# A change to a kernel

A Trainium2 kernel in raw Bass. Each change is traced through the code before it is run; then its result is given, and at the end why.

## The inputs

From the reference program:

~~~python
kernel_name = 'mk_early_fusion_d1_tok_img512_r4_66f2b7'
~~~

The reference program's inputs, by name, type and shape:

~~~text
x: float32 [32, 128, 50, 3]
txt: float32 [32, 128, 128]
L0_tok_W0: float32 [3, 64]
L0_tok_as0: float32 [4, 16]
L0_tok_ad0: float32 [4, 16]
L0_tok_bg0: float32 [64]
L0_tok_R0: float32 [3, 64]
L0_tok_g0: float32 [64]
L0_tok_b0: float32 [64]
L0_tok_W1: float32 [64, 128]
L0_tok_as1: float32 [4, 32]
L0_tok_ad1: float32 [4, 32]
L0_tok_bg1: float32 [128]
L0_tok_R1: float32 [64, 128]
L0_tok_g1: float32 [128]
L0_tok_b1: float32 [128]
L0_tok_W2: float32 [128, 64]
L0_tok_as2: float32 [4, 16]
L0_tok_ad2: float32 [4, 16]
L0_tok_bg2: float32 [64]
L0_tok_R2: float32 [128, 64]
L0_tok_g2: float32 [64]
L0_tok_b2: float32 [64]
L0_tok_fpW: float32 [3200, 128]
L0_tok_fpb: float32 [128]
L0_tok_fng: float32 [128]
L0_tok_fnb: float32 [128]
L0_tok_edge_index: int32 [2, 148]
L0_attn_w_k1: float32 [128, 128]
L0_attn_w_k2: float32 [128, 128]
L0_attn_w_v1: float32 [128, 128]
L0_attn_w_v2: float32 [128, 128]
L0_attn_w_q1: float32 [128, 128]
L0_attn_w_q2: float32 [128, 128]
L0_attn_conv_k_w: float32 [128, 1, 4]
L0_attn_conv_k_b: float32 [128]
L0_attn_conv_v_w: float32 [128, 1, 4]
L0_attn_conv_v_b: float32 [128]
L0_attn_conv_q_w: float32 [128, 1, 4]
L0_attn_conv_q_b: float32 [128]
L0_attn_gate_d_w: float32 [128, 128]
L0_attn_gate_d_b: float32 [128]
L0_attn_gate_lr_w: float32 [128, 128]
L0_attn_gate_lr_b: float32 [128]
L0_attn_gate_m_w: float32 [128, 128]
L0_attn_gate_m_b: float32 [128]
L0_attn_w_out: float32 [128, 128]
L0_attn_mem_w1: float32 [256, 128]
L0_attn_mem_w2: float32 [128, 256]
L0_attn_mom1: float32 [256, 128]
L0_attn_mom2: float32 [128, 256]
L0_ffn_router_w: float32 [8, 128]
L0_ffn_w1: float32 [8, 512, 128]
L0_ffn_b1: float32 [8, 512]
L0_ffn_w2: float32 [8, 128, 512]
L0_ffn_b2: float32 [8, 128]
~~~

## The kernel

This version passes the check below. Parts that the changes do not touch are left out, as marked.

~~~python
import math
import numpy as np
import concourse.bass as bass
from concourse import mybir
from contextlib import ExitStack
G, J, DIN = 4096, 50, 3
HEADS = 4
F0, F1, F2 = 64, 128, 64
P = 128
GH = 2
STEPS = G // (P * GH)
J_EDGES = 2 * (J - 1) + J
CJ = 4
NCH = (J + CJ - 1) // CJ
NCOL = CJ * P
JP = NCH * CJ
# ... lines 17 to 31 left out
TOK = GH * 2 * P
SQT = TASKS - (NT0 + 1) // 2
SQP = (NT0 + 1) // 2
E, FF = 8, 512
MT = FF // P
# ... lines 37 to 43 left out
NEG = -3.0e38
# ... lines 45 to 51 left out
def build(nc, A, out):
# ... lines 53 to 55 left out
    with ctx:
# ... lines 57 to 86 left out
        vec = const("vec")
# ... lines 88 to 90 left out
        rw, w1, w2, b2 = late_const("rw"), late_const("w1"), late_const("w2"), late_const("b2")
        iota8 = const("iota8")
        VEC = {n: k for k, n in enumerate(["bg1", "bg2", "g0", "b0", "g1", "b1", "g2", "b2",
                                           "cb", "cw0", "cw1", "cw2", "cw3"])}
        FB1 = len(VEC)
# ... lines 96 to 98 left out
        A0b = sb("A0b", [P, DIN, 8])
# ... lines 100 to 111 left out
        X0 = sb("X0", [P, GH, J, DIN])
        dX0 = sb("dX0", [P, GH, J + 1, DIN])
        N4 = GH * JP * HEADS
        NS = GH * (JP + 2) * 8
# ... lines 116 to 128 left out
        S = R[:, 0:NS12].rearrange("p (a j r) -> p a j r", a=GH, r=SW)
# ... lines 130 to 153 left out
        E0 = X1[:, z0:z0 + 3 * N4].rearrange("p (k a n) -> p k a n", k=3, a=GH)
        S0 = X1[:, z0 + 3 * N4:z0 + 3 * N4 + NS].rearrange("p (a j r) -> p a j r", a=GH, r=8)
        S2 = X1[:, z0 + 3 * N4 + NS:J * P].rearrange("p (a j r) -> p a j r", a=GH, r=8)
# ... lines 157 to 166 left out
        def edge_scores(l):
            if l == 0:
                return E0
# ... lines 170 to 175 left out
        SQ = sb("SQ", [P, SQN, NCOL])
# ... lines 177 to 179 left out
        HOT_D = SQ[0:EH, 0, 2 * J:2 * J + 2 * JP].rearrange("e (t j) -> e t j", t=2)
        CHAIN = SQ[0:J, 2, 0:J]
        CN = R[:, NS12:NS12 + J * JP // 2].bitcast(bf16).rearrange("p (j i) -> p j i", j=J)
        other = sb("other", [P, 1])
        flag = sb("flag", [P, 1], i32)
        g0 = NS12 + J * JP // 2 + 8
        GM, GD, GW, GR = (R[:, g0 + k * N4:g0 + (k + 1) * N4] for k in range(4))
        GK = SQ[:, 0, 2 * P:2 * P + JP]
# ... lines 188 to 190 left out
        GT4 = X1[:, GH * J * 12:GH * J * 12 + J * 12].rearrange("p (j h d) -> p j h d", h=HEADS, d=DIN)
# ... lines 192 to 206 left out
        XT2 = sb("XT2", [P, TOK])
# ... lines 208 to 214 left out
        HD = SQ[:, 2:2 + MT, :]
        banks = ctx.enter_context(nc.psum_tensor("bank", [P, 8, NCOL], fp32))
        bank = [banks[:, i, :] for i in range(8)]
# ... lines 218 to 238 left out
        def pair_out(l, m):
# ... lines 240 to 246 left out
                o = m * NCOL
                return X2[:, :, o:o + joints(m) * P]
            o, e = 2 * m * NCOL, min(2 * (m + 1) * NCOL, J * P)
# ... lines 250 to 256 stand in the diff
        def alpha_bank(l, k):
            return bank[(1, 2, 6, 7)[k] if l == 1 else (1, 2, 3, 4)[k]]
        c_early = sem("c_early")
# ... lines 260 to 263 left out
        seeded = sem("seeded")
        x0_in = sem("x0_in")
# ... lines 266 to 317 left out
        e0_ok = sem("e0_ok")
# ... lines 319 to 323 left out
        pool_link = sem("pool_link")
# ... lines 325 to 341 left out
        hid_ps = sem("hid_ps")
        hid_sb = sem("hid_sb")
# ... lines 344 to 366 left out
        def _(sp):
            for primed in (g_use, y_ok, ho_ok, eo_ps, d_ps, acc_ok, hid_sb, t_ok, stored):
# ... lines 369 to 371 left out
            for gh in range(GH):
                sp.dma_start(X0[:, gh, :, :], A["x"][0, gh]).then_inc(x0_in, 16)
            for name, t in late.items():
                sp.dma_start(t, A[name]).then_inc(c_loaded, 16)
            def next_pose(w):
                sp.wait_ge(y_ok, w + 2)
                for gh in range(GH):
                    sp.dma_start(X0[:, gh, :, :], A["x"][w + 1, gh]).then_inc(x0_in, 16)
# ... lines 380 to 400 left out
            with sp.If(graph == 0):
                next_pose(0)
                iteration(0, False, True)
                for s in range(1, STEPS - 1):
                    iteration(s, True, True)
                iteration(STEPS - 1, True, False)
                store(STEPS - 1)
            with sp.If(graph != 0):
                with sp.Fori(0, STEPS) as s:
                    step_any(s)
            sp.wait_ge(stored, STEPS * 32 + 1)
        @block.gpsimd
        def _(pool):
            TT = nc.gpsimd.tensor_tensor
            LINKS = 7
            links = [0]
            nc.gpsimd.memset(dX0[:], 0.0)
# ... lines 418 to 420 left out
            nc.gpsimd.memset(A2[:], 0.0)
            nc.gpsimd.memset(V2[:], 0.0).then_inc(seeded, 1)
            pool.wait_ge(seeded, 1)
# ... lines 424 to 430 stand in the diff
                links[0] = 0
                pool.wait_ge(x0_in, w * 32 + 32)
                for d in range(DIN):
                    for gh in range(GH):
                        sg, s2 = S0[:, gh, 1:J + 1, :], S2[:, gh, 1:J + 1, :]
                        xd = X0[:, gh, :, d:d + 1].to_broadcast([P, J, 8])
                        ad = A0b[:, d:d + 1, :].to_broadcast([P, J, 8])
                        last = TT(s2 if d else sg, xd, ad, ALU.mult)
                    link(last, w)
                    if d:
                        for gh in range(GH):
                            sg, s2 = S0[:, gh, 1:J + 1, :], S2[:, gh, 1:J + 1, :]
                            last = TT(sg, sg, s2, ALU.add)
                        link(last, w)
                TT(dX0[:, :, 1:J, :].rearrange("p a j d -> p a (j d)"),
                   X0[:, :, 1:J, :].rearrange("p a j d -> p a (j d)"),
                   X0[:, :, 0:J - 1, :].rearrange("p a j d -> p a (j d)"), ALU.subtract)
                nc.gpsimd.memset(S0[:, :, 0, :], 0.0)
                link(nc.gpsimd.memset(S0[:, :, J + 1:, :], 0.0), w)
            def edges_0(w):
                for k, (a, b) in enumerate(((1, 1), (2, 1), (0, 1))):
                    for gh in range(GH):
                        es, ed = S0[:, gh, a:a + JP, 0:4], S0[:, gh, b:b + JP, 4:8]
                        last = TT(E0[:, k, gh, :].rearrange("p (j h) -> p j h", h=4), es, ed, ALU.add)
                link(last, w)
                end = (J - 1) * 4
                before_memset(0)
                nc.gpsimd.memset(E0[:, 1, :, end:end + 4], NEG)
                nc.gpsimd.memset(E0[:, 2, :, 0:4], NEG).then_inc(e0_ok, 1)
            def squares_0(s):
                for n in range(0, NT0, 2):
# ... lines 462 to 466 left out
                    TT(SQ[:, n % SQN, 0:cols].rearrange("p (c t) -> p c t", t=P), z, z, ALU.mult).then_inc(sqp_ok, 1)
            def mean_differences(s, l):
                pool.wait_ge(exp_ok, s * 7 + 3 * l + 1)
                for sign, to in enumerate((2, 0)):
                    for gh in range(GH):
                        own, other = (S[:, gh, k:k + JP, 8:12].rearrange("p (m q) h -> p q m h", q=CJ) for k in (1, to))
                        o = gh * JP * HEADS
                        last = TT(DD[:, sign, o:o + JP * HEADS].rearrange("p (q m h) -> p q m h", q=CJ, h=HEADS),
                                  own, other, ALU.subtract)
                last.then_inc(dd_ok, 1)
            def difference_1(s, c):
# ... lines 478 to 480 left out
                last = TT(DX[:, c % 2, 0:k], X1[:, o + P:o + P + k], X1[:, o:o + k], ALU.subtract)
                if k < n:
                    last = TT(DX[:, c % 2, k:n], X1[:, o + k:o + n], X1[:, o + k:o + n], ALU.subtract)
                last.then_inc(dx_ok, 1)
            def take_behind(s, l, n):
# ... lines 486 to 489 left out
                TT(dst, dst, TQ[:, k % 3, 0:cols], ALU.subtract).then_inc(zs_ok, 1)
# ... lines 491 to 507 left out
            def iteration(s, nxt):
                layer_1(s)
                if nxt:
                    pool.wait_ge(r_ps, s * NPAIR + P0[1] + 1)
                    scores_0(s + 1)
                    edges_0(s + 1)
# ... lines 514 to 521 left out
            def step_any(s):
                squares_0(s)
                query_pads(s)
                pool.wait_ge(fp_ps, s + 1)
                pose_pads(s + 1)
# ... lines 527 to 534 stand in the diff
            with pool.If(graph == 0):
                squares_0(0)
                iteration(0, True)
                for s in range(1, STEPS - 1):
                    iteration(s, True)
                iteration(STEPS - 1, False)
            with pool.If(graph != 0):
                with pool.Fori(0, STEPS) as s:
                    step_any(s)
        @block.tensor
        def _(pe):
            pe.wait_ge(c_early, 16 * NEARLY)
            mm = nc.tensor.matmul
            for d in range(DIN):
                mm(bank[0][:, 8 * d:8 * d + 8], W0T[:, d:d + 1].to_broadcast([F0, P]), abd0[:], start=True, stop=True)
# ... lines 550 to 566 left out
            mm(bank[5][:, 0:1], other[0:J, 0:1].to_broadcast([J, P]), ones[0:J, 0:1], start=True, stop=True).then_inc(odd_ps, 1)
            pe.wait_ge(setup_sb, 2)
            def edge_counts():
                for j in range(J):
                    for t in range(2):
                        last = mm(bank[j // 9][:, j % 9 * JP:(j % 9 + 1) * JP], HOT_S[:, t, j:j + 1].to_broadcast([EH, P]),
# ... lines 573 to 803 left out
            def minus_mean(s, l, n):
# ... lines 805 to 808 left out
                for g in range(GH):
                    t = slice(64 * g, 64 * g + MR)
                    if l == 1 and g == gh:
                        last = mm(bZ[k % 2][:, 0:cols], selm[t, c:c + 1].to_broadcast([MR, P]), MB[0][t, 0:cols],
                                  start=False, stop=True)
                    elif l == 2:
                        last = mm(bZ[k % 2][64 * g:64 * g + 64, 0:cols], selm[t, c:c + 1].to_broadcast([MR, F2]),
# ... lines 816 to 830 left out
            def graph_layer(s, l, tail, moe):
# ... lines 832 to 835 left out
                for n in range(NT[l]):
# ... lines 837 to 857 left out
                    elif n % 4 == 3 and n >= 7 and not (n == 7 and l == 1 and tail):
                        variance(s, l, n // 4 - 1)
                if tail:
                    pe.wait_ge(d_sb, s * AGG + T0[l] - NT0 + NT[l])
                    up(s - 1, e, (0,))
                variance(s, l, BATCHES[l] - 2)
                if tail:
                    pe.wait_ge(t_ok, s * AGG + T0[l] - NT0 + NT[l] + 1)
                    up(s - 1, e, (1,))
                variance(s, l, BATCHES[l] - 1)
                if tail:
                    pe.wait_ge(hid_sb, (s - 1) * E * MT + e * MT + 2)
# ... lines 870 to 872 left out
            def token_logits(t):
                pe.wait_ge(xt_sb, t * 2 + 2)
                for q in range(4):
                    last = mm(bank[5][:, 8 * q:8 * q + 8], XT2[:, q * P:q * P + P], rw[:], start=True, stop=True)
                last.then_inc(lg_ps, 1)
            def up(t, e, units=range(MT)):
                for m in units:
# ... lines 880 to 886 stand in the diff
                    k = e * MT + m
                    pe.wait_ge(hid_sb, t * E * MT + k + 2)
                    for q in range(4):
                        last = mm(b[:, q * P:q * P + P], HD[:, m, q * P:q * P + P], w2[:, k * P:k * P + P],
                                  start=(m == 0 and q == 0), stop=(m == MT - 1), skip_group_check=True)
                if MT - 1 in units:
                    last.then_inc(eo_ps, 1)
            def added(t, e):
                pe.wait_ge(acc_ok, t * E + e + 2)
            def hidden_done(t, e):
                pe.wait_ge(hid_sb, t * E * MT + e * MT + MT + 1)
# ... lines 898 to 911 left out
            def window(w, main, tail, moe):
                t = w - 1
                if main:
# ... lines 915 to 922 left out
                            keep_warm(2 if n == 5 else 5, bank[0])
                            variance(w, 0, n // 4 - 1)
                    variance(w, 0, BATCHES[0] - 1)
# ... lines 926 to 938 stand in the diff
                    rstd_rows(w, 0)
# ... lines 940 to 949 stand in the diff
                    pe.wait_ge(q2_sb, t + 1)
                for m in range(PAIRS[0] + 2) if main else ():
                    if moe and m == 1:
                        down(t - 1, 5, (0, 1))
                        hidden_done(t - 1, 5)
                    if moe and m == 2:
                        down(t - 1, 5, (2, 3))
# ... lines 957 to 961 left out
                        scores(w, 0, (m - 3) // 2)
                    if m == 5 and tail:
                        key_norms(t)
# ... lines 965 to 974 stand in the diff
                                  start=True, stop=True)
                    last.then_inc(nb_ps, 1)
                if main:
# ... lines 978 to 984 left out
                if moe and main:
                    up(t - 1, 6)
                    up(t - 1, 7, (0, 1))
# ... lines 988 to 994 stand in the diff
                        last = mm(bank[0][:], mw2[:, m * P:m * P + P], MH[:, m, :], start=(m == 0), stop=(m == 1))
                    last.then_inc(rt_ps, 1)
# ... lines 997 to 1011 stand in the diff
                        pe.wait_ge(hid_sb, t * E * MT + 1)
                    alpha_parts(w, 1, 0 if moe else 12)
                if moe:
                    down(t - 1, 7, (2, 3))
                if tail and not main:
# ... lines 1017 to 1023 left out
            def experts(t):
                pe.wait_ge(lgm_ok, t + 1)
                for e in range(E):
# ... lines 1027 to 1031 left out
                    up(t, e)
# ... lines 1033 to 1036 left out
                    down(t, e)
            def iteration(s, tail, moe, nxt):
# ... lines 1039 to 1041 left out
                if tail:
                    up(t, 0, (2, 3))
                    down(t, 0, (0,))
# ... lines 1045 to 1047 left out
                if tail:
                    down(t, 0, (1, 2))
                    hidden_done(t, 0)
                pe.wait_ge(rp_ok, s * 3 + 2)
                for m in range(PAIRS[1] + 2):
                    if m == 2 and tail:
                        down(t, 0, (3,))
# ... lines 1055 to 1062 left out
                    if tail and 3 <= m < 7:
                        up(t, 1, (m - 3,))
                    if tail and 7 <= m < 11:
                        down(t, 1, (m - 7,))
# ... lines 1067 to 1071 left out
                if tail:
                    up(t, 2)
                    scores_taken(s, 2)
                    up(t, 3, (0, 1))
                    down(t, 2)
                    expert_bias(t)
                    up(t, 3, (2, 3))
                    pe.wait_ge(f_ok, s * 6 + 4)
                    down(t, 3, (0, 1))
                    hidden_done(t, 3)
                alpha_parts(s, 2, 0 if tail else 30)
                if tail:
                    down(t, 3, (2, 3))
                graph_layer(s, 2, tail, moe)
                variance_rows(s, 2)
                if tail:
                    up(t, 4, (2, 3))
                    down(t, 4, (0, 1))
# ... lines 1090 to 1092 left out
                if tail:
                    down(t, 4, (2,))
                    hidden_done(t, 4)
                pe.wait_ge(rp_ok, s * 3 + 3)
                for m in range(PAIRS[2] + 2):
                    if m == 2:
                        if tail:
                            down(t, 4, (3,))
# ... lines 1101 to 1157 left out
        def _(act):
# ... lines 1159 to 1214 left out
            def gelu(s, l, m):
                act.wait_ge(u_ok, s * NPAIR + P0[l] + m + 1)
                dst = pair_out(l, m)
                A_(dst, dst, ACT.Gelu, bias=v(f"b{l}"), scale=v(f"g{l}")).then_inc(x_ok, 1)
# ... lines 1219 to 1256 left out
            def square_any(s, l, n):
# ... lines 1258 to 1262 left out
                bias = bgc[:, l - 1:l]
                o = c * NCOL
                dst = X2[:, gh, o:o + cols] if l == 1 else X1[:, o:o + cols]
                A_(dst, bZ[k % 2][:, 0:cols], ACT.Identity, bias=bias).then_inc(zs_ok, 1)
                A_(SQ[:, n % SQN, 0:cols], bZ[k % 2][:, 0:cols], ACT.Square, bias=bias).then_inc(sq_ok, 1)
# ... lines 1268 to 1275 left out
            def graph_layer(s, l, tail, moe):
                take_d(s, l, 0)
                for n in range(NT[l] + 3):
# ... lines 1279 to 1284 left out
                    if n == NT[l] + 2 and moe:
                        hidden(s - 1, 0 if l == 1 else 4, (0,))
# ... lines 1287 to 1292 left out
                    if l == 1 and n == 13:
                        A_(carrier[:, 2:3], mhalf[:], ACT.Gelu)
            def attention_norm(t, part):
# ... lines 1296 to 1298 left out
                for k in range(4):
                    if part == 0:
                        last = A_(Xn[:, k, :], HN[:, k, :], ACT.Identity, bias=mv[:, k, 0:1], scale=-1.0)
# ... lines 1302 to 1304 left out
            def token_columns(t):
                act.wait_ge(xt_ps, t * 2 + 2)
                A_(XT2[:], bank[5][:], ACT.Copy, scale=-1.0).then_inc(xt_sb, 1)
# ... lines 1308 to 1311 left out
            def hidden(t, e, units=range(MT)):
                if 0 in units:
                    act.wait_ge(eo_ps, t * E + e + 1)
                if units == (0,) and e in (0, 4):
                    act.wait_ge(v_ps, (t + 1) * NBATCH + B0[2 if e else 1] + BATCHES[2 if e else 1] - 1)
# ... lines 1317 to 1323 stand in the diff
            def key_squares(t):
                act.wait_ge(qd_ok, t + 1)
                A_(QS, QD, ACT.Square).then_inc(cs_ok, 1)
            def window(w, main, tail, moe):
                t = w - 1
                for n in range(NT0) if main else ():
                    take_0(w, n)
                if main:
# ... lines 1332 to 1344 stand in the diff
                    act.wait_ge(q2_ps, t + 1)
# ... lines 1346 to 1352 stand in the diff
                for m in range(PAIRS[0]) if main else ():
                    gelu(w, 0, m)
                    if m == 2 and tail:
                        key_squares(t)
                    if m in (3, 6):
                        score_bank(w, 1, m // 6)
# ... lines 1359 to 1365 stand in the diff
                    for m in range(2):
                        act.wait_ge(mh_ps, t * 2 + m + 1)
                        A_(MH[:, m, :], bank[5 * m][:], ACT.Tanh, scale=0.5).then_inc(mh_th, 1)
                if moe and main:
                    hidden(t - 1, 6)
                if main and tail:
# ... lines 1372 to 1382 stand in the diff
                    attention_norm(t, 0)
                    attention_norm(t, 1)
                    token_columns(t)
                    token_weights(t)
            def experts(t):
                for e in range(E):
                    if e == 2:
                        gate_out(t)
                    hidden(t, e)
            def iteration(s, moe, nxt):
# ... lines 1393 to 1397 left out
                A_(carrier[:, 2:3], mhalf[:], ACT.Gelu)
                if moe:
                    hidden(t, 0, (1, 2, 3))
                rstd_out(s, 1)
                for m in range(PAIRS[1]):
                    gelu(s, 1, m)
                    if moe and 1 <= m < 5:
                        hidden(t, 1, (m - 1,))
# ... lines 1406 to 1408 left out
                if moe:
                    hidden(t, 2)
# ... lines 1411 to 1413 left out
                if moe:
                    hidden(t, 3)
# ... lines 1416 to 1420 left out
                A_(carrier[:, 2:3], mhalf[:], ACT.Gelu)
                if moe:
                    hidden(t, 4, (1, 2, 3))
# ... lines 1424 to 1434 left out
            def step_any(s):
# ... lines 1436 to 1438 left out
                for l in (1, 2):
# ... lines 1440 to 1445 left out
                    A_(carrier[:, 2:3], mhalf[:], ACT.Gelu)
# ... lines 1447 to 1456 left out
            with act.If(graph == 0):
# ... lines 1458 to 1464 left out
                for s in range(1, STEPS - 1):
                    iteration(s, True, True)
                iteration(STEPS - 1, True, False)
                experts(STEPS - 1)
            with act.If(graph != 0):
                softmax_any(0, 0)
                with act.Fori(0, STEPS) as s:
                    step_any(s)
        @block.vector
        def _(dve):
# ... lines 1475 to 1480 stand in the diff
            raw_to = raw0.rearrange("p (g j x r) -> p g j x r", g=GH, j=CJ, x=GH)
            for j in range(CJ):
# ... lines 1483 to 1494 left out
            for k, w in enumerate((W1, W2)):
# ... lines 1496 to 1502 left out
            for k in range(2):
                t = slice(64 * k, 64 * k + MR)
# ... lines 1505 to 1510 stand in the diff
                nc.vector.tensor_copy(A1[r, SW * gh:SW * gh + 8], bank[0][r, 32:40])
                TS(A1[r, SW * gh + 8:SW * gh + SW], MW[r, 0:4], 1.0 / F1, None, ALU.mult)
            nc.vector.tensor_copy(A2[:, 16:24], bank[0][:, 40:48])
            TS(A2[:, 24:28], MW[:, 4:8], 1.0 / F2, None, ALU.mult)
# ... lines 1515 to 1525 left out
            def edge_counts():
                dve.wait_ge(cn_ps, 1)
                for b in range((J + 8) // 9):
                    n = min(9, J - 9 * b)
                    last = nc.vector.tensor_copy(CN[:, 9 * b:9 * b + n, :].rearrange("p j i -> p (j i)"),
                                                 bank[b][:, 0:n * JP])
# ... lines 1532 to 1534 left out
            def link(ins):
                links[0] += 1
                ins.then_inc(dve_link, 1)
                dve.wait_ge(dve_link, start[0] + links[0])
            def write_y(gh, heads12):
                nc.vector.tensor_copy(Y[:, 0:J, gh, 0:12], heads12)
                return nc.vector.tensor_copy(Y[:, 0:J, gh, 12:15], X0[:, gh, :, :])
            def sets(fn, rows16, *tensors):
                for t, (m0, m1) in enumerate(((0, JS), (JS, NCH))):
# ... lines 1544 to 1546 left out
            def edge_sums(l, S):
                Eb = edge_scores(l)
                for k, (a, b) in enumerate(((1, 1), (2, 1), (0, 1))):
                    for gh in range(GH):
                        es, ed = S[:, gh, a:a + JP, 0:4], S[:, gh, b:b + JP, 4:8]
                        last = TT(Eb[:, k, gh, :].rearrange("p (q m h) -> p q m h", q=CJ, h=4),
                                  es.rearrange("p (m q) h -> p q m h", q=CJ),
                                  ed.rearrange("p (m q) h -> p q m h", q=CJ), ALU.add)
                link(last)
                end = ((J - 1) % CJ * NCH + (J - 1) // CJ) * 4
                nc.vector.memset(Eb[:, 1, :, end:end + 4], NEG)
                link(nc.vector.memset(Eb[:, 2, :, 0:4], NEG))
            def exponents(l, Fb, Mx):
                ef = edge_scores(l).rearrange("p k a n -> p (k a n)")
                ff = Fb[:].rearrange("p k n -> p (k n)")
                link(STT(ff, ef, 0.2, ef, ALU.mult, ALU.max))
                link(TT(Mx[:], Fb[:, 0, :], Fb[:, 1, :], ALU.max))
                link(TT(Mx[:], Mx[:], Fb[:, 2, :], ALU.max))
                if l == 0:
                    TT(Fb[:], Fb[:], Mx[:].unsqueeze(1).to_broadcast([P, 3, N4]), ALU.subtract).then_inc(f0_ok, 1)
                else:
                    for k in range(3):
                        TT(Fb[:, k, :], Fb[:, k, :], Mx[:], ALU.subtract).then_inc(f_ok, 1)
            def alphas(s, l, Fb, Mx, Al, parts=range(3)):
# ... lines 1571 to 1586 left out
                if 2 in parts:
                    link(TT(Al[:], Fb[:, 1:3, :], Mx[:].unsqueeze(1).to_broadcast([P, 2, N4]), ALU.mult))
            def split_alphas(s, l):
# ... lines 1590 to 1592 left out
                link(sets(lambda part, al, re: TT(re, al, part(0), ALU.subtract), 16, alf, ref))
                link(sets(lambda part, al, re: nc.vector.tensor_copy(part(1), re), 16, alf, ref))
                sets(lambda part, al, re: TT(part(2), re, part(1), ALU.subtract), 16, alf, ref).then_inc(parts_ok, 1)
            def means(s, l):
                link(TT(Al0f, Al.rearrange("p a n -> p (a n)"), Al0f, ALU.mult))
# ... lines 1598 to 1602 left out
                link(TT(rest, mu, PM[:, :, 0, :], ALU.subtract))
                link(nc.vector.tensor_copy(PM[:, :, 1, :], rest))
                TT(PM[:, :, 2, :], rest, PM[:, :, 1, :], ALU.subtract).then_inc(mu_ok, 1)
# ... lines 1606 to 1614 left out
            def coordinates_0(gh, parts=range(4)):
                def al(k):
                    o = gh * JP * HEADS
                    return Al0[:, k, o:o + J * HEADS].rearrange("p (j h) -> p j h", h=4)\
                        .unsqueeze(3).to_broadcast([P, J, HEADS, DIN])
                def heads(a):
                    return a.unsqueeze(2).to_broadcast([P, J, HEADS, DIN])
# ... lines 1622 to 1632 left out
            def exponents_0(w):
                dve.wait_ge(e0_ok, w + 1)
# ... lines 1635 to 1645 left out
            def attend_any(s, l):
# ... lines 1647 to 1662 left out
                def scores(jp):
# ... lines 1664 to 1666 left out
                    dve.drain()
                    STT(GW, GW, 0.2, GW, ALU.mult, ALU.max)
                    dve.drain()
                    for gh in range(GH):
                        TT(per_gh(GW, gh), per_gh(GW, gh), order(GK.unsqueeze(2).to_broadcast([P, JP, 4])), ALU.add)
                    dve.drain()
                def numerators(jp, again):
                    scores(jp)
                    TT(GW, GW, GM, ALU.subtract).then_inc(ge_in, 1)
# ... lines 1676 to 1678 left out
                    dve.drain()
                nc.vector.memset(GM, NEG)
                nc.vector.memset(GD, 0.0)
                dve.drain()
                with dve.Fori(0, J) as jp:
                    scores(jp)
                    TT(GM, GM, GW, ALU.max)
                    dve.drain()
                with dve.Fori(0, J) as jp:
                    numerators(jp, 0)
                    TT(GD, GD, GW, ALU.add)
                    dve.drain()
                TS(GD, GD, 0.5, None, ALU.max)
                dve.drain()
                nc.vector.reciprocal(GD, GD)
                dve.drain()
                if l == 0:
                    nc.vector.memset(GY.rearrange("p g j r -> p (g j r)"), 0.0)
                    dve.drain()
                    with dve.Fori(0, J) as jp:
                        numerators(jp, 1)
                        TT(GW, GW, GD, ALU.mult)
                        dve.drain()
                        for gh in range(GH):
# ... lines 1703 to 1705 left out
                            dve.drain()
                            TT(GY[:, gh, :, :], GY[:, gh, :, :], GT4.rearrange("p j h d -> p j (h d)"), ALU.add)
                            dve.drain()
# ... lines 1709 to 1726 left out
                def add_source(dst, src, gh, k):
                    h = HG[:, gh, :].unsqueeze(1).to_broadcast([P, k, P])
                    TT(TB[:, 0:k * P].rearrange("p (j g) -> p j g", j=k), src.rearrange("p (j g) -> p j g", j=k), h, ALU.mult)
                    dve.drain()
                    last = TT(dst, dst, TB[:, 0:k * P], ALU.add)
                    dve.drain()
                    return last
                with dve.Fori(0, J) as jp:
                    numerators(jp, 1)
                    TT(GW, GW, GD, ALU.mult)
                    dve.drain()
                    sets(lambda part, al, re: nc.vector.tensor_copy(part(0), al), 8, GW, GR)
                    dve.drain()
                    sets(lambda part, al, re: TT(re, al, part(0), ALU.subtract), 8, GW, GR)
                    dve.drain()
                    sets(lambda part, al, re: nc.vector.tensor_copy(part(1), re), 8, GW, GR)
                    dve.drain()
                    sets(lambda part, al, re: TT(part(2), re, part(1), ALU.subtract), 8, GW, GR).then_inc(g_parts, 1)
# ... lines 1745 to 1789 left out
            def neighbours(s, l, n):
# ... lines 1791 to 1808 left out
                TT(TQ[:, k % 3:4:3 - k % 3, 0:cols], bR[k % 2][:, :, 0:cols], both, ALU.mult).then_inc(t_ok, 1)
# ... lines 1810 to 1817 left out
            def rstd(s, l):
# ... lines 1819 to 1826 left out
                TT(RG[:, :, 2, :], vp, RG[:, :, 1, :], ALU.subtract).then_inc(rg_ok, 1)
                dve.wait_ge(zs_ok, s * TASKS + T0[l] + NT[l])
            def normalise(s, l, m):
# ... lines 1830 to 1842 left out
                TT(dst, dst, b, ALU.mult).then_inc(u_ok, 1)
# ... lines 1844 to 1858 left out
            def pose_token(t):
                dve.wait_ge(fp_ps, t + 1)
                pose = Hf[:].rearrange("p (g h) d -> p g h d", g=GH)[:, :, 0, :]
                def row(k):
                    return rows[:, k * P:k * P + P].unsqueeze(1).to_broadcast([P, GH, P])
# ... lines 1864 to 1867 left out
                for gh in range(GH):
                    h = Hf[:, 2 * gh, :]
                    last = TS(h, h, mv[:, gh, 0:1], rs[:, gh:gh + 1], ALU.subtract, ALU.mult)
                link(last)
                link(TT(pose, pose, row(1), ALU.mult))
# ... lines 1873 to 1875 left out
                for k in range(4):
                    last = TS(Xn[:, k, :], Hf[:, k, :], mv[:, k, 0:1], rs[:, k:k + 1], ALU.subtract, ALU.mult)
                last.then_inc(h_ok, 1)
            def query_silu(t):
                dve.wait_ge(q1_th, t + 1)
                STT(Q1, QD, 1.0, bank[2][:], ALU.add, ALU.mult).then_inc(q1_sb, 1)
            def convolve(t):
# ... lines 1883 to 1885 left out
                link(TS(qd, QC[:, :, 3:3 + 2 * P], v("cw3"), v("cb"), ALU.mult, ALU.add))
                for k in range(3):
                    ins = STT(qd, QC[:, :, k:k + 2 * P], v(f"cw{k}"), qd, ALU.mult, ALU.add)
# ... lines 1889 to 1891 left out
            def conv_silu(t):
                dve.wait_ge(qd_th, t + 1)
                STT(QD, QS, 1.0, QD, ALU.add, ALU.mult).then_inc(qd_ok, 1)
# ... lines 1895 to 1898 left out
            def keys(t):
                dve.wait_ge(nb_ps, t + 1)
                TT(KN, QD, bank[0][:], ALU.mult).then_inc(kn_ok, 1)
            def memory_silu(t):
                for m in range(2):
                    dve.wait_ge(mh_th, t * 2 + m + 1)
                    STT(MH[:, m, :], MH[:, m, :], 1.0, bank[5 * m][:], ALU.add, ALU.mult).then_inc(mh_sb, 1)
# ... lines 1906 to 1910 left out
            def logits(t):
# ... lines 1912 to 1914 left out
                TT(LG[:], lg3, mx4[:].unsqueeze(2).to_broadcast([P, 4, 8]), ALU.subtract).then_inc(lgm_ok, 1)
            def top_two(t, part):
                if part == 0:
# ... lines 1918 to 1920 left out
                    link(TT(PB[:], LG[:], den4[:].unsqueeze(2).to_broadcast([P, 4, 8]), ALU.mult))
                elif part == 1:
# ... lines 1923 to 1926 left out
                elif part == 2:
# ... lines 1928 to 1931 left out
                elif part == 3:
# ... lines 1933 to 1935 left out
                elif part == 4:
                    link(nc.vector.reciprocal(mx4[:], mx4[:]))
                    link(TT(gw[:], top[:, :, 0:2], mx4[:].unsqueeze(2).to_broadcast([P, 4, 2]), ALU.mult))
                else:
                    i3 = iota8[:].rearrange("p (t e) -> p t e", t=4)
                    for k in range(2):
                        g = gate if k == 0 else gtmp
                        link(TT(g[:], i3, tif[:, :, k:k + 1].to_broadcast([P, 4, 8]), ALU.is_equal))
                        link(TT(g[:], g[:], gw[:, :, k:k + 1].to_broadcast([P, 4, 8]), ALU.mult))
                    TT(gate[:], gate[:], gtmp[:], ALU.add).then_inc(gate_ok, 1)
            def add_expert(t, e):
                if e == 0:
                    dve.wait_ge(gate_ok, t + 1)
                    dve.wait_ge(stored, t * 32 + 1)
                dve.wait_ge(eo_ps, t * E + e + 2)
                dve.wait_ge(acc_ok, t * E + e + 1)
                b = bank[expert_bank(e)]
                for k in range(4):
                    last = STT(Ho[:, k, :], b[:, k * P:k * P + P], gate[:, k, e:e + 1], (Ho if e else HN)[:, k, :],
                               ALU.mult, ALU.add)
                last.then_inc(acc_ok, 1)
# ... lines 1957 to 1961 left out
            def window(w, main, tail, moe):
                t = w - 1
                if tail:
                    pose_token(t)
                if main:
# ... lines 1967 to 1975 stand in the diff
                        conv_silu(t)
                    if m == PAIRS[0] - 1 and tail:
                        key_norms(t)
                    if m == PAIRS[0] - 1 and moe:
                        add_expert(t - 1, 5)
                if tail and not main:
# ... lines 1982 to 1985 left out
                if main:
# ... lines 1987 to 1991 left out
                if main and chain[0]:
# ... lines 1993 to 1996 left out
                if moe and main:
                    add_expert(t - 1, 6)
                if tail:
                    attention_out(t)
                if moe and main:
                    add_expert(t - 1, 7)
# ... lines 2003 to 2005 left out
                if tail and not main:
                    if moe:
                        add_expert(t - 1, 6)
                        add_expert(t - 1, 7)
                    logits(t)
            def iteration(s, moe, nxt):
# ... lines 2012 to 2020 left out
                for m in range(PAIRS[1]):
                    normalise(s, 1, m)
                    if moe and m == 1:
                        add_expert(t, 0)
                    if moe and m == 11:
                        add_expert(t, 1)
# ... lines 2027 to 2034 left out
                if moe:
                    add_bias(t)
                    add_expert(t, 2)
                    add_expert(t, 3)
# ... lines 2039 to 2047 left out
                for m in range(PAIRS[2]):
                    normalise(s, 2, m)
                    if moe and m == 1:
                        add_expert(t, 4)
# ... lines 2052 to 2054 left out
            def experts(t):
                for part in range(6):
                    top_two(t, part)
                for e in range(E):
                    if e == 2:
                        add_bias(t)
                    add_expert(t, e)
            def step_any(s):
                links[0] = 0
# ... lines 2064 to 2076 left out
                dve.wait_ge(e0_ok, s + 2)
# ... lines 2078 to 2081 left out
            with dve.If(graph == 0):
# ... lines 2083 to 2088 left out
                for s in range(1, STEPS - 1):
# ... lines 2090 to 2094 left out
            with dve.If(graph != 0):
                edge_counts()
                dve.wait_ge(e0_ok, 1)
# ... lines 2098 to 2193 left out
~~~

## The check

Each version is built for the chip and then run in the instruction-level simulator with its race detector on. The run must end, and the outputs must be finite and agree with the reference within bounds. A version can fail by a data race, a semaphore race, a deadlock, NaN or inf, wrong values, a read of memory that it has not written, or a refusal by the build. The simulator fills memory that was never written with NaN and refuses most reads of bytes that still belong to an earlier tile. The race detector takes semaphore waits and drains, with what follows from them, as order. Queue order serves between TensorE's matmuls and transposes, except in the row-tile case below; on another engine it does not order a compute instruction's write after an earlier compute instruction's read, whatever the distance. It also counts as data races, when nothing orders them, two engines on one PSUM bank and 32-partition quadrant, reads included; two matmuls from different row tiles of one tiling mode into one bank and quadrant; and two Pool instructions in which different Q7 cores both read or both write the same 16 partitions, the cores being counted from each operand's start partition. A wait on an engine's compute instruction covers its earlier compute instructions. Most reads of SBUF or PSUM bytes last written under another tensor's name are refused, padding included.

## Change 1, to the kernel above

~~~diff
--- before.py
+++ after.py
@@ -250,7 +250,9 @@
             return X1[:, o:e]
         def expert_bank(e):
             return (5, 5, 6, 7, 5, 5, 4, 3)[e]
-        def hidden_bank(e, m):
+        def hidden_bank(e, m, t):
+            if e == 6 and isinstance(t, int) and t == STEPS - 2:
+                return bank[6 + m % 2]
             if e in (0, 4):
                 return bank[(0, 2, 1, 2)[m]]
             return bank[{1: (0, 4), 3: (3, 4), 5: (6, 7)}.get(e, (1, 2))[m % 2]]
@@ -424,7 +426,7 @@
             def link(ins, w):
                 links[0] += 1
                 ins.then_inc(pool_link, 1)
-                pool.wait_ge(pool_link, w * LINKS + links[0])
+                pool.wait_ge(pool_link, w * LINKS + (links[0] - LINKS))
             def before_memset(k):
                 TT(spare[:, k:k + 1], mhalf[:], mhalf[:], ALU.add)
             def scores_0(w):
@@ -527,8 +529,6 @@
                 scores_0(s + 1)
                 edges_0(s + 1)
             pool.wait_ge(setup_sb, 2)
-            scores_0(0)
-            edges_0(0)
             pool.wait_ge(flag_ok, 1)
             nc.gpsimd.memset(Y[:].rearrange("p x a r -> p (x a r)"), 1.0).then_inc(y_pad, 1)
             graph = pool.value_load(flag[0:1, 0:1])
@@ -880,7 +880,7 @@
                     k = e * MT + m
                     if m >= 2 or e == 7:
                         pe.wait_ge(hid_sb, t * E * MT + k)
-                    mm(hidden_bank(e, m), w1[:, k * P:k * P + P], XT2[:], start=True, stop=True).then_inc(hid_ps, 1)
+                    mm(hidden_bank(e, m, t), w1[:, k * P:k * P + P], XT2[:], start=True, stop=True).then_inc(hid_ps, 1)
             def down(t, e, units=range(MT)):
                 b = bank[expert_bank(e)]
                 for m in units:
@@ -926,13 +926,18 @@
                     if moe:
                         up(t - 1, 5, (0,))
                     variance_rows(w, 0)
+                if moe and not main:
+                    up(t - 1, 5)
+                    down(t - 1, 5)
                 if tail:
                     pe.wait_ge(h_ok, t + 1)
                     columns_of(Xn, bank[1])
                     pe.wait_ge(xt_sb, t * 2 + 1)
                     mm(bank[2][:], wq1[:], XT[:], start=True, stop=True).then_inc(q1_ps, 1)
-                if moe:
-                    up(t - 1, 5, (1,) if main else (0, 1))
+                if moe and main:
+                    up(t - 1, 5, (1,))
+                elif moe:
+                    up(t - 1, 6, (0, 1))
                 if main:
                     if not moe:
                         keep_warm(8, bank[3])
@@ -940,10 +945,10 @@
                 if tail:
                     pe.wait_ge(q1_sb, t + 1)
                     mm(bank[1][:], wq2[:], Q1, start=True, stop=True).then_inc(q2_ps, 1)
-                if moe:
+                if moe and main:
                     up(t - 1, 5, (2, 3))
-                    if not main:
-                        down(t - 1, 5)
+                elif moe:
+                    up(t - 1, 6, (2, 3))
                 if main:
                     pe.wait_ge(rp_ok, w * 3 + 1)
                 if tail:
@@ -965,10 +970,10 @@
                 if tail:
                     if not main:
                         if moe:
-                            up(t - 1, 6, (0, 1))
+                            down(t - 1, 6)
                         key_norms(t)
                         if moe:
-                            up(t - 1, 6, (2, 3))
+                            up(t - 1, 7, (0, 1))
                     pe.wait_ge(nr_ok, t + 1)
                     for q in range(4):
                         last = mm(bank[0][:, q * P:q * P + P], rs[:, q:q + 1].to_broadcast([P, P]), ident,
@@ -988,7 +993,7 @@
                     scores_taken(w, 1)
                     down(t - 1, 6)
                 elif moe:
-                    down(t - 1, 6, (0, 1))
+                    up(t - 1, 7, (2, 3))
                 if tail:
                     pe.wait_ge(mh_sb, t * 2 + 2)
                     for m in range(2):
@@ -997,15 +1002,13 @@
                 if moe and main:
                     up(t - 1, 7, (2, 3))
                 elif moe:
-                    down(t - 1, 6, (2, 3))
+                    down(t - 1, 7, (0, 1))
                 if tail:
                     pe.wait_ge(rt_sb, t + 1)
                     for q in range(4):
                         last = mm(bank[5][:, q * P:q * P + P], RT[:, q * P:q * P + P], wout[:], start=True, stop=True)
                     last.then_inc(o_ps, 1)
-                if moe and not main:
-                    up(t - 1, 7)
-                if moe:
+                if moe and main:
                     down(t - 1, 7, (0, 1))
                 if main and tail:
                     if moe:
@@ -1317,7 +1320,7 @@
                 for m in units:
                     k = e * MT + m
                     act.wait_ge(hid_ps, t * E * MT + k + 1)
-                    A_(HD[:, m, :], hidden_bank(e, m), ACT.Gelu, bias=vec[:, FB1 + k:FB1 + k + 1]).then_inc(hid_sb, 1)
+                    A_(HD[:, m, :], hidden_bank(e, m, t), ACT.Gelu, bias=vec[:, FB1 + k:FB1 + k + 1]).then_inc(hid_sb, 1)
             def gate_out(t):
                 act.wait_ge(gt_ps, t + 1)
                 A_(GT[0:E, :], bank[5][0:E, :], ACT.Copy).then_inc(gt_sb, 1)
@@ -1332,13 +1335,15 @@
                     variance_out(w, 0)
                     if not tail:
                         A_(carrier[:, 2:3], mhalf[:], ACT.Gelu)
+                if moe and not main:
+                    hidden(t - 1, 5)
                 if tail:
                     act.wait_ge(xt_ps, t * 2 + 1)
                     A_(XT, bank[1][:], ACT.Copy).then_inc(xt_sb, 1)
                     act.wait_ge(q1_ps, t + 1)
                     A_(QD, bank[2][:], ACT.Tanh, scale=0.5).then_inc(q1_th, 1)
                 if moe:
-                    hidden(t - 1, 5, (0, 1))
+                    hidden(t - 1, 5 if main else 6, (0, 1))
                 if main:
                     rstd_out(w, 0)
                 if tail:
@@ -1346,7 +1351,7 @@
                     A_(QC[:, :, 3:], bank[1][:].rearrange("p (b t) -> p b t", b=GH), ACT.Copy, scale=0.5)\
                         .then_inc(q2_sb, 1)
                 if moe:
-                    hidden(t - 1, 5, (2, 3))
+                    hidden(t - 1, 5 if main else 6, (2, 3))
                 if tail:
                     act.wait_ge(cv_ok, t + 1)
                     A_(QS, QD, ACT.Tanh, scale=0.5).then_inc(qd_th, 1)
@@ -1359,7 +1364,7 @@
                 if tail and not main:
                     key_squares(t)
                 if moe and not main:
-                    hidden(t - 1, 6)
+                    hidden(t - 1, 7, (0, 1))
                 if main:
                     scores_out(w, 1)
                 if tail:
@@ -1372,11 +1377,13 @@
                     numerators(w, 1, Fb)
                 if moe and main:
                     hidden(t - 1, 7, (0, 1))
+                elif moe:
+                    hidden(t - 1, 7, (2, 3))
                 if tail:
                     act.wait_ge(rt_ps, t + 1)
                     A_(RT, bank[0][:], ACT.Copy, scale=0.5).then_inc(rt_sb, 1)
-                if moe:
-                    hidden(t - 1, 7, (2, 3) if main else range(MT))
+                if moe and main:
+                    hidden(t - 1, 7, (2, 3))
                 if main and tail:
                     alphas_out(w, 1)
                 if tail and not main:
@@ -1475,6 +1482,35 @@
             TT, TS, STT = nc.vector.tensor_tensor, nc.vector.tensor_scalar, nc.vector.scalar_tensor_tensor
             LINKS_ANY = 99
             links, start = [0], [0]
+            def first_scores():
+                dve.wait_ge(x0_in, 32)
+                dve.wait_ge(seeded, 1)
+                for d in range(DIN):
+                    for gh in range(GH):
+                        sg, s2 = S0[:, gh, 1:J + 1, :], S2[:, gh, 1:J + 1, :]
+                        xd = X0[:, gh, :, d:d + 1].to_broadcast([P, J, 8])
+                        ad = A0b[:, d:d + 1, :].to_broadcast([P, J, 8])
+                        TT(s2 if d else sg, xd, ad, ALU.mult)
+                    dve.drain()
+                    if d:
+                        for gh in range(GH):
+                            sg, s2 = S0[:, gh, 1:J + 1, :], S2[:, gh, 1:J + 1, :]
+                            TT(sg, sg, s2, ALU.add)
+                        dve.drain()
+                TT(dX0[:, :, 1:J, :].rearrange("p a j d -> p a (j d)"),
+                   X0[:, :, 1:J, :].rearrange("p a j d -> p a (j d)"),
+                   X0[:, :, 0:J - 1, :].rearrange("p a j d -> p a (j d)"), ALU.subtract)
+                nc.vector.memset(S0[:, :, 0, :], 0.0)
+                nc.vector.memset(S0[:, :, J + 1:, :], 0.0)
+                dve.drain()
+                for k, (a, b) in enumerate(((1, 1), (2, 1), (0, 1))):
+                    for gh in range(GH):
+                        es, ed = S0[:, gh, a:a + JP, 0:4], S0[:, gh, b:b + JP, 4:8]
+                        TT(E0[:, k, gh, :].rearrange("p (j h) -> p j h", h=4), es, ed, ALU.add)
+                dve.drain()
+                end = (J - 1) * 4
+                nc.vector.memset(E0[:, 1, :, end:end + 4], NEG)
+                nc.vector.memset(E0[:, 2, :, 0:4], NEG).then_inc(e0_ok, 1)
             dve.wait_ge(c_early, 16 * NEARLY)
             nc.vector.tensor_copy(EN, edges).then_inc(en_ok, 1)
             raw_from = raw0s.rearrange("p (j g x k r) -> p j g x k r", j=CJ, g=GH, x=GH, k=CJ)
@@ -1505,6 +1541,8 @@
                 TT(selm[t, :], MS[t, :], ident[t, 64 * k + 2 * NCH:64 * k + 3 * NCH], ALU.add)
             dve.wait_ge(setup_ps, 1)
             nc.vector.tensor_copy(A0b[:].rearrange("p d r -> p (d r)"), bank[0][:, 0:24])
+            dve.drain()
+            first_scores()
             dve.wait_ge(seeded, 1)
             for gh in range(GH):
                 r = slice(64 * gh, 64 * gh + 64)
@@ -1967,9 +2005,9 @@
                     rstd(w, 0)
                 if tail:
                     query_silu(t)
+                    if moe and not main:
+                        add_expert(t - 1, 5)
                     convolve(t)
-                if moe and not main:
-                    add_expert(t - 1, 5)
                 for m in range(PAIRS[0]) if main else ():
                     normalise(w, 0, m)
                     if m == 2 and tail:
~~~

### Trace

1. The diff, hunk by hunk.
 - `hidden_bank(e, m, t)`: for e=6 with a Python-int t equal to STEPS-2, PSUM banks 6/7 replace 1/2. The calls in `up` and `hidden` pass t.
 - Pool `link`: the `pool_link` threshold drops by LINKS=7.
 - Pool: `scores_0(0)` and `edges_0(0)` are removed.
 - PE `window` with not main: expert 5 moves to the front, 6 and 7 move up. Banks 5, 6, 7, 4, 1, 2, 3; semaphores hid_ps, eo_ps, hid_sb.
 - ACT `window` with not main: hidden 5, 6, 7 are reordered to suit.
 - DVE: `first_scores` (S0, S2, dX0, E0, A0b, X0, e0_ok) is called after the A0b copy and a drain.
 - DVE `window`: `add_expert(t - 1, 5)` moves before `convolve`.

2. Does the lower link threshold still wait for its own instruction? Links per pose are 1 for d=0, 2 for d=1, 2 for d=2, 1 for the memset and 1 for the edges: 7 = LINKS. The first call is now w=1: its first link brings the count to 1 and waits for 7+1-7=1; its seventh waits for 7. For w=2 the waits are 8 to 14, and for w=15 they are 99 to 105. In `step_any`, `scores_0(s + 1)` has w=1 at s=0, which gives the same numbers. Every wait equals the exact count.

3. Who supplies the inputs of `first_scores`? X0 comes from two DMAs of 16 each, and `dve.wait_ge(x0_in, 32)` is their full sum. The next X0 load waits for y_ok ≥ 2 with one primed, so it cannot add to x0_in before a DVE `write_y`. dX0 is zeroed by a Pool memset before the increment of `seeded`, and `dve.wait_ge(seeded, 1)` covers earlier Pool instructions. A0b is copied on DVE and followed by `dve.drain()`. S2 is written at d=1 in rows 1..50 before it is added.

4. DVE hazards inside it. The products of d=1 write S2, a drain follows, the add reads S2, another drain follows, and d=2 overwrites S2 after that drain. The S0 memsets cover row 0 and rows 51..53, with JP=52 and 54 rows; the edge slices reach 2+52=54, in bounds. The final drain precedes the edge reads. E0 is written, drained, then partly overwritten with NEG. The layout `p (j h)` and the column (J-1)*4=196 match the removed Pool code. Operands are SBUF with all 128 partitions, so the starting quadrants agree. Nothing here reads an unwritten row.

5. Could e0_ok be met by the wrong increment, now that two engines raise it? DVE raises it to 1. Pool's first increment comes after `x0_in` ≥ 64, which needs y_ok from a later DVE instruction. The unrolled path also waits for r_ps, the looped path for fp_ps. The increments are therefore ordered, and the `e0_ok` wait of w+1 keeps its meaning. The same chain orders Pool's later writes of S0, S2 and dX0 after DVE's.

6. The removed Pool calls stood after `pool.wait_ge(setup_sb, 2)`. That wait remains and still orders Pool's later reads of A0b. DVE now writes X1 before that point, though. Is any setup scratch in that part of X1 still being read? The placements of raw0, MW and W0T are left out. CHAIN and HOT_D are printed in SQ, CN in R; no printed line puts a live setup operand under S0, S2 or E0. This stays a residual risk.

7. Do PE and ACT choose the same bank for expert 6? STEPS=16. The last window has w=16, so t-1=14=STEPS-2 on both engines. Window 15 passes 13 and keeps 1/2. The final `experts` passes 15. A loop register fails `isinstance` on both sides.

8. Last window, expert 5, with T=14. `up(T,5)` fills banks 6, 7, 6, 7; m=2 waits hid_sb ≥ 32T+22, which with one primed means hidden 20 is read. `down(T,5)` waits through 32T+25. ACT now begins with `hidden(t - 1, 5)`, needing eo_ps ≥ 8T+6, expert 4's down. No token step is needed, so no cycle.

9. `down(T,5)` now writes bank 5 before the h_ok wait. Is expert 4's result already read? DVE reads it at m=1 of layer 2's normalise loop; later `u_ok` increments follow it and gelu waits for u_ok. PE's later waits on layer 2 results are left out, as is the bank which `pose_token` reads. No printed line shows fp output in 5, 6 or 7.

10. Expert 6. Banks 6/7 are free because `down(T,5)` waited for all four hiddens. `hidden(6,(0,1))` needs eo_ps ≥ 8T+7, supplied by that down. Between them PE writes bank 1 and bank 2 for the query; these no longer meet expert 6. PE waits q1_sb, DVE waits q1_th, and ACT copies bank 1 after q2_ps. `down(T,6)` writes bank 4 behind waits for hid_sb ≥ 32T+26 through 32T+29. The bank of PE `key_norms` is left out; the original placed it while banks 1/2 held unread hiddens, and later nb uses bank 0.

11. Expert 7 goes into banks 1/2. Bank 1's last reader is covered by `pe.wait_ge(q2_sb, t + 1)`, and bank 2's readers by q1_sb. Waits for m=0..3 are 32T+28 to 32T+31. m=3 waits for 30 hiddens, 7.1 included, and ACT runs `hidden(7,(0,1))` right after key_squares and before the memory tanh. HD is free for it through eo_ps ≥ 8T+8, raised by `down(T,6)`.

12. Cycle check through the tail. PE: key norms, up 7(0,1), nb, up 7(2,3), mh_sb, rt_ps, down 7(0,1), rt_sb, o_ps, down 7(2,3). ACT: key squares, hidden 7(0,1), memory tanh, hidden 7(2,3), RT copy. Each ACT wait on PE is met by an earlier PE instruction, and the reverse. The down of units 0 and 1 needs hiddens that ACT issued before the memory tanh. It closes.

13. DVE: `add_expert(T,5)` needs eo_ps ≥ 8T+7, which PE gives before the h_ok wait, so it cannot block `convolve`. It now reads bank 5 earlier, ahead of the memory and output matmuls there. Experts 6 and 7 stay in banks 4 and 3 until DVE adds them after `attention_out`; no printed tail write touches 3 or 4. `add_expert` reads HN only at e=0, so its update is harmless. XT2 is rewritten by ACT only after hidden 7, hence after `up(T,7)`.

14. Weighing. Every counted semaphore agrees and no cycle appears. The riskiest new access is the earlier write of banks 5 to 7 before h_ok; expert 4's read is followed by later u_ok increments, but the pooling bank and PE's final waits are unseen. For the DVE start-up, `seeded`, `x0_in` and the drains close the printed hazards. The forecast is a pass, with a data race as the main alternative.

Verdict before the run: it passes the check (chance of passing: 75 in 100).

### Result

The version passed the check. It also gave the right result on a Trainium2 chip.

## Why change 1 passed

A near version deadlocked:

~~~text
DeadlockException: Deadlock detected!
simulate(): machine quiescent with 76 timeline(s) still parked — deadlock:
  core 0 I-106: parked on SemWait { wait: SyncWait { sync_type: semaphore, id: 132, ant_name: Some("z_ps"), wait_mode: sem_ge_imm, wait_value: Some(53), wait_reg: None }, receive_overhead_ns: 0 }
  core 0 I-25120: parked on SemWait { wait: SyncWait { sync_type: semaphore, id: 112, ant_name: Some("f_ok"), wait_mode: sem_ge_imm, wait_value: Some(4), wait_reg: None }, receive_overhead_ns: 8 }
[cut]
~~~

From that version to this one:

~~~diff
--- before.py
+++ after.py
@@ -427,5 +427,5 @@
                 links[0] += 1
                 ins.then_inc(pool_link, 1)
-                pool.wait_ge(pool_link, w * LINKS + links[0])
+                pool.wait_ge(pool_link, w * LINKS + (links[0] - LINKS))
             def before_memset(k):
                 TT(spare[:, k:k + 1], mhalf[:], mhalf[:], ALU.add)
~~~

The place most easily broken is the shared link count on Pool. Change 1 takes `scores_0(0)` and `edges_0(0)` away, so the first call has w=1. The seven links per pose (1+2+2 in the three rounds of d, 1 after the memset, 1 after the edges) now start from a `pool_link` of 0. `pool.wait_ge(pool_link, w * LINKS + (links[0] - LINKS))` asks for 1 to 7 at w=1 and 99 to 105 at w=15, which is exactly what has been raised each time.

The near version keeps `w * LINKS + links[0]`. Its first link raises the count to 1 and then waits for 8. The only instructions that raise `pool_link` come behind that wait on the same queue, so Pool stops for good inside pose 0's iteration.

The printed part of the message does not name `pool_link`. It shows waits on `z_ps` 53 and `f_ok` 4, and `s * 6 + 4` gives 4 at s=0, the layer-2 stage of pose 0. These are likely victims of the stopped Pool. The deciding rule comes from the code: a wait cannot exceed the increments that can arrive before it.

The other new order is closed by `dve.wait_ge(x0_in, 32)`, `dve.wait_ge(seeded, 1)`, the drain before the call of `first_scores`, the drains in it and DVE's later waits on `e0_ok`.

The trace in hindsight. The forecast was right. Step 2 decided it: it counted seven links and found the waits 1 to 7, 8 to 14 and 99 to 105, all of which recount correctly. 

Step 6 (setup scratch under X1), step 9 (`pose_token`'s bank and PE's layer 2 waits) and step 10 (the bank of `key_norms`) rested on left-out lines. The pass settles them for the simulated path. Which branch of `graph` that run took is not printed, so step 2's `step_any` case rests on the code alone.

To carry over. When the first trip of a sequence moves to another engine, recount every cumulative semaphore threshold that the remaining trips use, starting from the first trip that is left. Where an engine waits on a link count that it alone raises, the first wait must not exceed what that engine has raised by then.
